# A change to a kernel

A Trainium2 kernel in raw Bass. Each change is traced through the code before it is run; then its result is given, and at the end why.

## The inputs

From the reference program:

~~~python
kernel_name = 'mk_macaron_d1_jaxref_r8_3e8491'
~~~

The reference program's inputs, by name, type and shape:

~~~text
L0_attn_x: float32 [8, 256, 256]
L0_attn_wq_idx: float32 [256, 2048]
L0_attn_wk_idx: float32 [256, 128]
L0_attn_w_iw: float32 [256, 16]
L0_attn_wq: float32 [256, 2048]
L0_attn_wk: float32 [256, 128]
L0_attn_wv: float32 [256, 128]
L0_attn_wo: float32 [2048, 256]
L0_ffn_gate_w: float32 [256, 8]
L0_ffn_w_gate: float32 [8, 256, 176]
L0_ffn_w_up: float32 [8, 256, 176]
L0_ffn_w_down: float32 [8, 176, 256]
L0_ffn_sw_gate: float32 [256, 352]
L0_ffn_sw_up: float32 [256, 352]
L0_ffn_sw_down: float32 [352, 256]
~~~

## The kernel

This version passes the check below. Parts that the changes do not touch are left out, as marked.

~~~python
import numpy as np
import concourse.bass as bass
import concourse.mybir as mybir
from collections import Counter
from contextlib import ExitStack
T = 2048
D = 256
DW = D + 2
NG = 4
GT = 512
NH = 16
NE = 8
HE = 176
NT = 39
NX = 7
BLOCK = 2432
PLACES = ([4608 + BLOCK * e for e in range(8)], [0, 2432, 4864, 8192, 10624, 13056, 16384, 18816])
ROOM = 2176
SPARE = NE * ROOM
CLEAR = 9
CLEARS = -(-(SPARE // 128 + 1) // CLEAR)
BATCHES = (((0, 1), (2, 3)), ((0, 1), (2,), (3,)))
NEG = -1e30
MARK = -3e38
SCALE = float(128) ** -0.5
EPS = 1e-5
TILES = [(b, h, 384 * b + 128 * h, 128 * (h + 1)) for b in range(2) for h in range(2)]
def order():
    def bring(*names):
        return [("bring", q) for q in names]
    def split(eh, el, *names):
        return [("split", q, eh, el) for q in names]
    def high(*names):
        return [("hi", q, "act") for q in names]
    def low(*names):
        return [("lo", q, "dve") for q in names]
    def lifts(*names):
        return [("lift", q) for q in names if q[3]]
    def centre(key, g, at, *engines):
        k = 4 // len(engines)
        return [("centre", key, g, at, eng, k * i, k) for i, eng in enumerate(engines)]
    def part(n, q):
        return ("ex", n, q // 2, q % 2)
    def scatters(n, *groups):
        return [st for r in range(2) for g in groups for st in
                [("tag", n, g)] * r + [("scatter", n, i, r) for i in range(4 * g, 4 * g + 4)]]
    def marks(n, *groups):
        return [("mark", n, g, 0) for g in groups]
    def spread(n, g, r):
        return [("scatter", n, i, r) for i in range(4 * g, 4 * g + 4)]
# ... lines 51 to 80 left out
    def prefetch(n):
        return [("fetch", n, j) for j in range(NX - 1)]
# ... lines 83 to 100 left out
    def fill1(s, late):
        if (s, late) == (1, 0):
            yield ("tables", 0)
        elif (s, late) == (2, 0):
            yield from [("zfill", 0), ("offs", 0, 7)]
        o, p, q = (0, 0, 2, 4, 6, 8, 11, 14, 16, 16)[s:s + 3]
        if late:
            yield from low(*parts[p:min(q, 9)]) + split("act", "dve", *parts[max(p, 9):max(q, 9)])
        else:
            yield from lifts(*parts[o:p])
        if (s, late) == (7, 1):
            yield from prefetch(0)
    yield from shared(0, [0, 2], fill1, 1)
    def fill2(j):
        names = [("sm", 1)] + [("wqi", k) for k in range(4)]
        if j >= 6 and j % 4 == 2:
            i = (j - 6) // 4
            if i and i <= len(names):
                yield from split("pool", "pool", names[i - 1])
            if i < len(names):
                yield from bring(names[i])
    yield from sparse(0, fill2)
    def weigh(name):
        return bring(name) + split("pool", "pool", name)
# ... lines 125 to 172 left out
    def begin_topk(g):
        left.extend((what, g, b, r) for b in range(2) for what, r in [("best", r) for r in range(4)] + [("mask", 0)])
        return [("causal", g, 0), ("causal", g, 1)]
    def drip(k):
        out = left[:k]
        del left[:k]
        return out
    nextq = [0]
    def ahead_to(U):
        while nextq[0] <= min(U, 63):
            yield ("q", nextq[0])
            nextq[0] += 1
# ... lines 185 to 347 left out
    def fill5(s, late):
        if late and s in (1, 2, 3):
            yield from sums[(0, 0, 1, 4, 6)[s]:(0, 1, 4, 6)[s]]
    yield from shared(1, [3], fill5)
    yield from sums[6:]
def buffer(key, g):
    return {"m0": (0, 1, 2, 3), "a": (1, 1, 1, 1), "q": (4, 4, 4, 4), "m1": (1, 5, 0, 6)}[key][g]
def slot(key, g):
    return {"m0": (0, 1, 2, 3), "a": (0, 1, 1, 1), "q": (0, 0, 0, 1), "m1": (4, 5, 0, 1)}[key][g]
def turned(which, g):
    return "q" if which and g in (1, 2) else "a"
def task(st):
    n, g, i = st[1:4]
    return 3 * ((0, 3, 1, 2), (0, 1, 2, 3))[n][g] + i
# ... lines 362 to 420 left out
    def __init__(self, e):
        self.e, self.had = e, {}
    def wait_ge(self, sem, value):
        if value > self.had.get(sem.name, 0):
            self.e.wait_ge(sem, value)
            self.had[sem.name] = value
def macaron_kernel(nc, x, cst_in, row_in, gw_in, wsh_in, wex_in, wqi_in, ws_in, wiw_in, wq_in, wo_in, out):
# ... lines 428 to 432 left out
    ALU = mybir.AluOpType
    ACT = mybir.ActivationFunctionType
    AX = mybir.AxisListType
# ... lines 436 to 438 left out
    with ctx:
        def sb(name, shape, dt=f32, stack=ctx):
            return stack.enter_context(nc.sbuf_tensor(name, shape, dt))
        def dram(name, shape, dt=f32):
            return nc.dram_tensor(name, shape, dt, kind="Internal").ap()
        def carve(arena, o, shape):
            v = arena[:, o:o + int(np.prod(shape))]
            if len(shape) == 2:
                v = v.rearrange("p (a b) -> p a b", b=shape[1])
            elif len(shape) == 3:
                v = v.rearrange("p (a b c) -> p a b c", b=shape[1], c=shape[2])
            return v
        def f(ap):
            return ap.bitcast(f32)
        X = sb("X", [128, 16, D])
        with ExitStack() as fs:
            XN23 = sb("XN23", [128, 2, 4, DW], f32, fs)
        with ExitStack() as fs:
            RAW = sb("RAW", [128, 31232], f32, fs)
        RT = sb("RT", [128, 7168], f32r)
        RR = sb("RR", [128, 24064], f32r)
        R1 = RR[:, 0:21504]
        RAWT, RAWR = RAW[:, 0:7168], RAW[:, 7168:31232]
        stage = sb("stage", [128, 2, 768])
# ... lines 463 to 468 left out
        SEL = sb("SEL", [128, 16, NE], bf16)
        TOT = sb("TOT", [128, 4, NE], bf16)
        XI = sb("XI", [128, 2, 16], u32)
        IDX = sb("IDX", [128, 8], u32)
# ... lines 473 to 475 left out
        PA = sb("PA", [128, 2816])
        ROW = sb("ROW", [128, 120])
        st6 = sb("st", [128, 16, 6])
        mv = sb("mv", [128, 16, 2])
        nt = sb("nt", [128, 16, 4])
        PS = [ctx.enter_context(nc.psum_tensor(f"ps{i}", [128, 512], f32)) for i in range(8)]
        XG = [dram(f"xg{n}", [SPARE + 128, DW]) for n in range(2)]
        YR = [dram(f"yr{n}", [2 * T + 128 * NT, D]) for n in range(2)]
        XN = carve(PA, 0, (4, DW))
        small = {}
        b = 4 * DW
        for name, shape in (("LG", (16, NE)), ("O1", (16, NE)), ("O2", (16, NE)), ("EX", (16, NE)), ("MS", (16, NE)),
                            ("T1", (16, NE)), ("T2", (16, NE)), ("m1", (16,)), ("m2", (16,)), ("k1", (16,)), ("m1x", (16,)),
                            ("ts8", (NE,)), ("NTI", (NE,)), ("NTF", (NE,)), ("BE", (NE,)), ("IB", (NE,)), ("DE", (NE,)),
                            ("ST2", (NE,)), ("OC", (2,)), ("MM", (NE, NE)), ("gw", (2, NE)), ("wiw", (2, NH)),
                            ("upper", (128,))):
            small[name] = carve(PA, b, shape)
            b += int(np.prod(shape))
        OFF, ROWS, CNTR = (PA[0:1, b + 40 * k:b + 40 * k + num].bitcast(i32) for k, num in enumerate((NT, NT, NE)))
        assert b + 88 <= 2816
        LG, O1, O2, EX, MS, T1, T2, m1, m2, k1, m1x, ts8, NTI, NTF, BE, IB, DE, ST2, OC, MM, gw, wiw, upper = small.values()
        less, first, wt = ROW[:, 0:64], ROW[:, 64:72], ROW[:, 72:80]
        steps, pcol, p128 = [ROW[:, 80:88], ROW[:, 88:96]], ROW[:, 96:97], ROW[:, 97:98]
        token = ROW[:, 98:114]
        class Work:
            def __init__(self, FA, RA):
                F = lambda o, *shape: carve(FA, o, shape)
                self.XF = F(1536, DW)
                self.YS = F(5 * DW, 4, D)
                self.back = F(0, 4, D)
                o = 5 * DW + 4 * D
                self.SM, self.TM = F(o, 2, GT), F(o + 1024, 2, GT)
                self.S, self.G = F(o, 2, 176), F(o + 352, 2, 256)
                self.XS = [F(DW * k + (o + 864 - 5 * DW if k > 4 else 0), DW) for k in range(NX)]
                self.GH, self.GL = carve(RA, 0, (3, GT)), carve(RA, 1536, (3, GT))
                self.XTH, self.XTL = carve(RA, 0, (3, D)), carve(RA, 768, (3, D))
                self.GTH, self.GTL = carve(RA, 1536, (2, D)), carve(RA, 2048, (2, D))
        with ExitStack() as fs:
            M0 = Work(sb("FA1", [128, 4362], f32, fs), sb("RA1", [128, 3072], f32r, fs))
        with ExitStack() as fs:
            A = lambda name, shape, dt=f32: sb(name, shape, dt, fs)
            SP = A("SP", [128, 2, 2, 384])
            W = [PA[:, 2048:2816], A("W", [128, 768])]
            PTH = R1[:, 16384:17152].rearrange("p (h n) -> p h n", h=2)
            PTL = R1[:, 17152:17920].rearrange("p (h n) -> p h n", h=2)
            OH, OL = R1[:, 17920:18432], R1[:, 18432:18944]
            QIH = R1[:, 18944:19200].rearrange("p (b n) -> p b n", b=2)
            QIL = R1[:, 19200:19456].rearrange("p (b n) -> p b n", b=2)
            QH = R1[:, 19456:20480].rearrange("p (r b n) -> p r b n", r=4, b=2)
            QL = R1[:, 20480:21504].rearrange("p (r b n) -> p r b n", r=4, b=2)
            QF = A("QF", [128, 4, 2, 128])
            KF = A("KF", [128, 2, 128])
            KH, KL = A("KH", [128, GT], f32r), A("KL", [128, GT], f32r)
            VH, VL = A("VH", [128, 4, 128], f32r), A("VL", [128, 4, 128], f32r)
            M8 = A("M8", [128, 4, 8])
            NB, SM, RC = (A(q, [128, 2, 4]) for q in ("NB", "SM", "RC"))
            R = A("R", [128, 2, 384])
            with ExitStack() as gs:
                KIH, KIL = sb("KIH", [128, GT], f32r, gs), sb("KIL", [128, GT], f32r, gs)
                IW = sb("IW", [128, 4, NH], f32, gs)
            with ExitStack() as gs:
                K2 = sb("K2", [128, 4, DW], f32, gs)
            I, IM = PA[:, 0:768], PA[:, 768:1536]
            KIF, QIF = carve(PA, 1536, (2, 128)), carve(PA, 1792, (2, 128))
        with ExitStack() as fs:
            FA = sb("FA", [128, 4362], f32, fs)
            M1 = Work(FA, sb("RA", [128, 3072], f32r, fs))
        MOE = [M0, M1]
        BLANK = [M0.XF[:, 0:DW], stage[:, 0, 0:DW]]
        IDLE = stage[:, 1, 0:256].bitcast(bf16)
        LT = [stage[0:2 * NE, 0, 0:GT], stage[0:2 * NE, 1, 256:256 + GT]]
        SHELF = [stage[:, 0, :], stage[:, 1, :]]
        NORMED = [XN, xn, XN23[:, 0], XN23[:, 1], carve(stage[:].rearrange("p a b -> p (a b)"), 0, (4, D)),
                  K2, carve(FA, 0, (4, DW))]
        BACK = [[M0.back, XN[:, :, 0:D]], [carve(RAWR, 1024 * k, (4, D)) for k in range(8)]]
        SLOTS = [(xh[:, k], xl[:, k]) for k in range(2)]
        SLOTS += [(carve(a_, o, (2, GT)), carve(a_, o + 1024, (2, GT)))
                  for a_, o in ((RT, 2064), (RT, 4112), (RT, 4608), (RR, 21504))]
        names = ["x0", "x1", "x2", "x3", "ident", "upper", "gw", "iwl", "row", "full0", "full1", *(f"raw{i}" for i in range(19)), "hi_act", "hi_pool", "lifted",
                 "lo_dve", "lo_pool", "ones", "upperb", "blank", "rstd", "xn_dve", "xn_act", "xt", "xh",
                 "ghi", "gates", "warm", "turnable", "gate", "selected", "cnt", "xi", "cntr", "offc", "offp", "off", "shifted", "expd", "raised", "idx",
                 "weights", "marked", *(f"sct{g}" for g in range(4)), "zf",
                 "gu", "gh",
                 "gl", "down", "xres", "tx", "xth", "hid", "sil", "tg", "gth", "sink", "kproj", "kf", "kh", "val",
                 "vr", "vh", "vl", "iwp", "qip", "qif", "qih", "lgp", "relu", "acc", "causal", "bias", "qp", "qf", "qh",
                 "sc", "exp", "rc", "scaled", "pt", "pth", "ov", "oh", "y", "dve", "pool",
                 *(f"bank{k}" for k in range(8)), *(f"xs{k}" for k in range(NX)), *(f"yst{k}" for k in range(4)),
                 *(f"back{k}" for k in range(8)), *(f"gain{g}" for g in range(4)), *(f"out{g}" for g in range(4))]
        S = {q: ctx.enter_context(nc.semaphore(f"s_{q}")) for q in names}
        block = ctx.enter_context(nc.Block())
        def weight(name):
            what, k = name[0], name[-1]
            if what == "sm":
                return ws_in[:, 256 * k:256 * k + 256], 256, (RR[:, 23552:24064] if k == 2 else
                                                              RT[:, 6144 + 512 * k:6656 + 512 * k])
            if what == "sh":
                return wsh_in[k], 768, (RR, RT)[name[1]][:, 1536 * k:1536 * k + 1536]
            if what == "ex":
                _, n, e, p = name
                w, o = (704, 0) if p == 0 else (512, 704)
                a = PLACES[n][e] + 2 * o
                return wex_in[e][:, o:o + w], w, RR[:, a:a + 2 * w]
            if what == "wqi":
                return wqi_in[k], 512, (RR[:, 15360 + 1024 * k:16384 + 1024 * k] if k > 5 else
                                        RT[:, 1024 * k:1024 * k + 1024])
            src, arena = {"wq": (wq_in, R1), "wo": (wo_in, R1[:, 8192:16384])}[what]
            return src[k], 512, arena[:, 1024 * k:1024 * k + 1024]
# ... lines 583 to 591 left out
        def hi_of(name):
            eng, value = upper_of[name]
            return S["hi_" + eng], value
        def lo_of(name):
            eng, value = stored[name]
            return S["lo_" + eng], value
        def span(m, q):
            return slice(4 * BATCHES[m][q][0], 4 * BATCHES[m][q][-1] + 4)
        def fetches(n, j):
            k = j % NX
            return n * len(range(k, NT, NX)) + j // NX + 1
        def stores(n, j):
            k = j % 4
            return n * len(range(k, NT, 4)) + j // 4 + 1
        def back(m, g, r):
            k = 2 * g + r
            return BACK[m][k], k, 1 + m if k < 2 else 1
        def own(name):
            return name[2] if name[0] == "sh" else 3 + 2 * name[2] + name[3]
        def room(name, w):
            if name[0] == "sh":
                o = 1536 * name[2] + 768
                return (RAWR, RAWT)[name[1]][:, o:o + 768]
            if name[0] == "ex":
                _, n, e, p = name
                o = PLACES[n][e] + (1408 if p else 0) + w
                return RAWR[:, o:o + w]
            return SHELF[landed[name][0]][:, 0:w]
        def arrived(name):
            if name[0] in ("sh", "ex"):
                return S[f"raw{own(name)}"], 16 * (name[1] + 1)
            return S[f"full{landed[name][0]}"], 16 * landed[name][1]
        GU = [st for st in stages if st[0] == "gu"]
        TURNS = {}
# ... lines 626 to 628 left out
        LOGITS = {st[1:3]: st for st in stages if st[0] == ("logits" if st[1:2] == (1,) else "unturn")}
        LAST = [[st for st in stages if st[0] == "count" and st[1] == m][-1] for m in range(2)]
        OFFS = [st for st in stages if st[0] == "offs"]
        PLACED = {(st[1], g): at[st].get("place", 0) + 1 for st in stages if st[0] == "place" for g in BATCHES[st[1]][st[2]]}
        CENTRED = {}
# ... lines 634 to 636 left out
        MARKED = {st[1:]: at[st].get("mark", 0) + 1 for st in stages if st[0] == "mark"}
        WEIGHED = {(st[1], g): at[st].get("choose", 0) + 1 for st in stages if st[0] == "choose"
                   for g in BATCHES[st[1]][st[2]]}
        def returned(m, g, r):
            return YR[m][T * r + 512 * g:T * r + 512 * g + 512, :].rearrange("(p t) d -> p t d", t=4)
        def drained(st, bank):
            return S[f"bank{bank}"], at[st].get(("bank", bank), 0) + 1
        def tm_done(c):
            if c < 0:
                return S["bank2"], 0
            return drained(GU[c], 2 + c % 2)
        def x_split(key, g):
            return [drained(*turn) for turn in TURNS[key, g]]
        def x_unread(key, g):
            if key == "m0":
                return S["gu"], 0
            if key == "a":
                return (S["gu"], (6, 24)[g]) if g < 2 else (S["qip"], 16 * g)
            if key == "q":
                return S["qp"], 16 * g
            return ((S["qip"], 64), (S["qip"], 64), (S["qp"], 48), (S["qp"], 64))[g]
        @block.tensor
        def _(e):
            t = Lane(e)
            regs = {}
            def three(o, pairs, first=True, last=True):
                seq = [q for lh, ll, rh, rl in pairs for q in ((lh, rh), (lh, rl), (ll, rh))]
                for i, (a, c) in enumerate(seq):
                    ins = e.matmul(o, a, c, start=first and i == 0, stop=last and i == len(seq) - 1,
                                   skip_group_check=True)
                return ins
            def plain(o, a, c, start=True, stop=True):
                return e.matmul(o, a, c, start=start, stop=stop, skip_group_check=True)
            def split_x(w, o, h, key, g):
                H, L = SLOTS[slot(key, g)]
                return [(w[:, o + 128 * dc:o + 128 * dc + 128], w[:, h + o + 128 * dc:h + o + 128 * dc + 128],
                         H[:, dc, :], L[:, dc, :]) for dc in range(2)]
            def narrow(bank, key, g, w, k):
                H, L = SLOTS[slot(key, g)]
                for i in range(4):
                    o, tok = 2 * k * i, slice(128 * i, 128 * i + 128)
                    for dc in range(2):
                        plain(PS[bank][:, o:o + 2 * k], H[:, dc, tok], w[:, dc, :], dc == 0, False)
                        ins = plain(PS[bank][:, o:o + k], L[:, dc, tok], w[:, dc, 0:k], False, dc == 1)
                return ins
            def products(bank, b, F, H, L, KXF, KXH, KXL):
                o, kb = PS[bank], slice(256 * b, 256 * b + 256)
                plain(o[:, 0:128], F[:, b, :], KXF[:, b, :])
                return three(o[:, 128:384], [(H[:, b, :], L[:, b, :], KXH[:, kb], KXL[:, kb])])
            for st in stages:
                kind, a, n = st[0], st[1:], at[st]
                def free(bank):
                    t.wait_ge(S[f"bank{bank}"], n.get(("bank", bank), 0))
                    t.wait_ge(S["xres"], n.get(("emptied", bank), 0))
# ... lines 691 to 706 left out
                elif kind == "logits" and a[0] == 0:
# ... lines 708 to 710 left out
                    H, L = SLOTS[slot("m0", g)]
# ... lines 712 to 731 left out
                elif kind == "count":
                    m, q, bank = a
                    groups = BATCHES[m][q]
                    o, num = 4 * groups[0], 4 * len(groups)
                    t.wait_ge(S["selected"], n.get("count", 0) + 1)
                    t.wait_ge(S["ones"], 1)
                    t.wait_ge(S["upperb"], 1)
# ... lines 739 to 743 left out
                    for i in range(num if q else 0):
                        plain(PS[bank][:, 8 * i:8 * i + 8], onesb[:], TOT[:, q, :], False, False)
                    plain(PS[bank][:, 8 * num:8 * num + 8], onesb[:], TOT[:, q + 1, :], True, True).then_inc(S["cnt"], 1)
                elif kind == "offs":
                    m, bank = a
                    t.wait_ge(S["offc"], m + 1)
                    free(bank)
                    plain(PS[bank][0:1, 0:NT], OC[0:NT, 0:1], ident[0:NT, 0:NT])
                    plain(PS[bank][0:1, 64:64 + NT], OC[0:NT, 1:2], ident[0:NT, 0:NT]).then_inc(S["offp"], 1)
                elif kind == "gu":
                    m, g, i = a
# ... lines 755 to 763 left out
                elif kind == "down":
# ... lines 765 to 767 left out
                    GH, GL = MOE[m].GH, MOE[m].GL
# ... lines 769 to 778 left out
                elif kind == "turn_x":
                    m, j = a
                    t.wait_ge(S[f"xs{j % NX}"], 16 * fetches(m, j))
                    bank = j % 2
                    free(bank)
# ... lines 784 to 787 left out
                elif kind == "hidden":
# ... lines 789 to 799 left out
                    for dc in range(2):
                        H, L = (v[:, j % 3, 128 * dc:128 * dc + 128] for v in (MOE[m].XTH, MOE[m].XTL))
# ... lines 802 to 814 left out
                elif kind == "sink":
# ... lines 816 to 819 left out
                    H, L = MOE[m].GTH[:, j % 2, :], MOE[m].GTL[:, j % 2, :]
# ... lines 821 to 825 left out
                elif kind == "project":
# ... lines 827 to 832 left out
                    H, L = SLOTS[slot(key, g)]
# ... lines 834 to 854 left out
                elif kind == "iw":
# ... lines 856 to 859 left out
                    free(1)
                    narrow(1, "a", g, wiws, NH).then_inc(S["iwp"], 1)
                elif kind in ("qi", "q"):
                    g, h = a if kind == "qi" else divmod(a[0], 16)
# ... lines 864 to 871 left out
                elif kind == "l":
# ... lines 873 to 878 left out
                    F, H, L = (QF[:, h % 4], QH[:, h % 4], QL[:, h % 4]) if g < 2 else (QIF, QIH, QIL)
# ... lines 880 to 882 left out
                elif kind == "scores":
                    U = a[0]
# ... lines 885 to 894 left out
                elif kind == "flip_p":
                    U = a[0]
# ... lines 897 to 904 left out
                elif kind == "pv":
                    U = a[0]
# ... lines 907 to 917 left out
                elif kind == "wo":
                    U = a[0]
# ... lines 920 to 939 left out
        def _(e):
            t = Lane(e)
            def copy(o, i):
                return e.activation(o, i, ACT.Copy)
            for st in stages:
# ... lines 945 to 956 left out
                elif kind == "gates":
                    t.wait_ge(S["gw"], 16)
                    copy(gws[:, :, 0:NE], gw).then_inc(S["ghi"], 1)
                    t.wait_ge(S["iwl"], 16)
                    copy(wiws[:, :, 0:NH], wiw).then_inc(S["ghi"], 1)
                elif kind == "centre" and a[3] == "act":
                    key, g, o, _, from_, num = a
                    t.wait_ge(S["rstd"], n["moments"])
                    t.wait_ge(S["xt"], n.get(("flipped", buffer(key, g)), 0))
                    if key == "a":
                        t.wait_ge(S["sct1"], 128)
# ... lines 968 to 991 left out
                elif kind == "shift":
                    r = span(*a)
                    t.wait_ge(S["shifted"], n.get("shift", 0) + 1)
                    e.activation(EX[:, r, :], EX[:, r, :], ACT.Exp).then_inc(S["expd"], 1)
                    e.activation(m2[:, r], m2[:, r], ACT.Exp).then_inc(S["raised"], 1)
                elif kind == "tm":
                    m, g, i = a
# ... lines 999 to 1002 left out
                    t.wait_ge(S["idx"], n.get("turn_x", 0))
                    e.activation(MOE[m].SM[:, s % 2, :], PS[s % 2][:, :], ACT.Silu).then_inc(S[f"bank{s % 2}"], 1)
                elif kind == "gh":
                    m, g, i = a
                    s, c = task(st), n.get("gh", 0)
                    t.wait_ge(*tm_done(c))
                    t.wait_ge(S["down"], c - 2)
                    copy(MOE[m].GH[:, s % 3, :], MOE[m].TM[:, s % 2, :]).then_inc(S["gh"], 1)
                elif kind == "turn_x":
                    m, j = a
# ... lines 1013 to 1015 left out
                    if j == 0:
                        t.wait_ge(S["down"], n["down"])
                    copy(MOE[m].XTH[:, j % 3, :], PS[j % 2][:, 0:256]).then_inc(S["xth"], 1)
                elif kind == "hidden":
                    m, j = a
# ... lines 1021 to 1023 left out
                    if j == 0:
                        t.wait_ge(*tm_done(n["tm"] - 1))
                    e.activation(MOE[m].S[:, j % 2, :], PS[2 + j % 2][:, 0:176], ACT.Silu).then_inc(S["sil"], 1)
                elif kind == "turn_g":
                    m, j = a
                    c = NT * m + j
                    t.wait_ge(S["tg"], c + 1)
                    t.wait_ge(S["sink"], c - 1)
                    copy(MOE[m].GTH[:, j % 2, :], PS[4 + j % 2][:, 0:256]).then_inc(S["gth"], 1)
                elif kind == "sink" and a[1] % 2 == 0:
                    m, j = a
                    t.wait_ge(S["sink"], NT * m + j + 1)
                    t.wait_ge(S[f"yst{j % 4}"], 16 * (stores(m, j) - 1))
                    copy(MOE[m].YS[:, j % 4, :], PS[6][:, 0:256]).then_inc(S["bank6"], 1)
                elif kind == "attention":
                    t.wait_ge(S["down"], n["down"])
# ... lines 1040 to 1045 left out
                elif kind == "project":
                    which, g = a
                    c = n.get("project", 0)
                    XF, XH = ((KIF, KIH), (KF, KH))[which]
# ... lines 1050 to 1063 left out
                elif kind in ("qi", "q"):
                    if kind == "qi":
# ... lines 1066 to 1068 left out
                        if g < 2:
                            F, H = QF[:, h % 4], QH[:, h % 4]
                            t.wait_ge(S["lgp"], 2 * (c - 3))
                        else:
                            F, H = QIF, QIH
                            t.wait_ge(S["lgp"], 2 * c)
                    else:
                        c = a[0]
                        h = c % 16
                        F, H = QF[:, h % 4], QH[:, h % 4]
# ... lines 1079 to 1084 left out
                elif kind == "l":
                    c = n.get("l", 0)
                    for b in range(2):
                        t.wait_ge(S["lgp"], 2 * c + b + 1)
                        t.wait_ge(S["acc"], 4 * c - 2 + 2 * b)
                        if b == 0:
                            t.wait_ge(S["vl"], 2 * n.get("values", 0))
                        e.activation(R[:, b, :], PS[1 + b][:, 0:384], ACT.Relu).then_inc(S[f"bank{1 + b}"], 1)
                elif kind == "scores":
                    U = a[0]
# ... lines 1095 to 1103 left out
                elif kind == "flip_p":
                    U = a[0]
# ... lines 1106 to 1109 left out
                elif kind == "pv":
                    U = a[0]
# ... lines 1112 to 1115 left out
        def _(e):
# ... lines 1117 to 1119 left out
            def then(ins):
                own[0] += 1
                ins.then_inc(S["dve"], 1)
                return own[0]
            def after(value):
                t.wait_ge(S["dve"], value)
            def tt(o, p, q, alu):
                return e.tensor_tensor(o, p, q, alu)
            def ts(o, i, p, q, o1, o2=ALU.bypass):
                return e.tensor_scalar(o, i, p, q, o1, o2) if q is not None else e.tensor_scalar(o, i, p, None, o1)
            for st in stages:
                kind, a, n = st[0], st[1:], at[st]
                def x_ready(key, g):
                    if key == "m0":
                        t.wait_ge(S[f"x{g}"], 16)
                    elif key == "a" and g:
                        t.wait_ge(S[f"gain{g}"], 32)
                    else:
                        t.wait_ge(S["xres"], whole[0 if key == "a" else "a", g])
                if kind == "blank" and a[0] == 0:
                    then(e.memset(TOT[:, 0, :], 0.0))
                    e.memset(onesb[:], 1.0).then_inc(S["ones"], 1)
                    t.wait_ge(S["upper"], 16)
                    e.tensor_copy(upperb[:], upper).then_inc(S["upperb"], 1)
                if kind == "blank":
                    m = a[0]
# ... lines 1146 to 1148 left out
                    t.wait_ge(S["row"], 16)
                    ts(BLANK[m][:, D + 1:D + 2], pcol, float(4 * T + 128 * NT), None, ALU.add).then_inc(S["blank"], 1)
                elif kind == "gates":
                    t.wait_ge(S["ghi"], 1)
                    tt(gws[:, :, NE:2 * NE], gw, f(gws[:, :, 0:NE]), ALU.subtract).then_inc(S["gates"], 1)
                    t.wait_ge(S["ghi"], 2)
                    tt(wiws[:, :, NH:2 * NH], wiw, f(wiws[:, :, 0:NH]), ALU.subtract).then_inc(S["gates"], 1)
                elif kind == "stats":
                    key, first_, num, o = a
# ... lines 1158 to 1189 left out
                elif kind == "centre" and a[3] == "dve":
                    key, g, o, _, from_, num = a
                    t.wait_ge(S["rstd"], n["moments"])
                    t.wait_ge(S["xt"], n.get(("flipped", buffer(key, g)), 0))
                    if key == "a":
                        t.wait_ge(S["sct1"], 128)
# ... lines 1196 to 1206 left out
                elif kind in ("flip", "half"):
                    key, g = a[0:2]
                    H, L = SLOTS[slot(key, g)]
# ... lines 1210 to 1212 left out
                elif kind == "unturn" or kind == "logits" and a[0] == 1:
# ... lines 1214 to 1222 left out
                    after(c)
                    tt(LG[:, 4 * g:4 * g + 4, :], LG[:, 4 * g:4 * g + 4, :], two[:, :, 1, :], ALU.add).then_inc(
                        S[f"bank{bank}"], 1)
                elif kind in ("pick", "sel"):
# ... lines 1227 to 1237 left out
                    for src, top, one in ((LG, m1, O1),) if kind == "pick" else ((MS, m2, O2),):
# ... lines 1239 to 1245 left out
                        after(c)
                        c = then(tt(one[:, r, :], T1[:, r, :], across(k1), ALU.is_equal))
                        after(c)
                        if one is O1:
                            c = then(e.scalar_tensor_tensor(MS[:, r, :], O1[:, r, :], MARK, LG[:, r, :],
                                                            ALU.mult, ALU.add))
                            after(c)
                    if kind == "pick":
                        continue
                    c = then(tt(SEL[:, r, :], O1[:, r, :], O2[:, r, :], ALU.add))
                    after(c)
                    c = then(e.tensor_reduce(ts8, SEL[:, r, :].rearrange("p t e -> p e t"), AX.X, ALU.add))
                    after(c)
                    tt(TOT[:, q + 1, :], TOT[:, q, :], ts8, ALU.add).then_inc(S["selected"], 1)
                elif kind == "place":
                    m, q, bank = a
                    groups = BATCHES[m][q]
                    o, num = 4 * groups[0], 4 * len(groups)
                    r = slice(o, o + num)
                    last = q + 1 == len(BATCHES[m])
                    starts = first.rearrange("p (o e) -> p o e", o=1).to_broadcast([128, num, NE])
                    ps = PS[bank]
                    t.wait_ge(S["cnt"], n.get("place", 0) + 1)
# ... lines 1269 to 1290 left out
                    after(c2)
                    e.tensor_copy(XI[:, 1, r], k1[:, r]).then_inc(S["xi"], 1)
                elif kind == "tables":
                    m = a[0]
# ... lines 1295 to 1315 left out
                    after(c)
                    e.tensor_scalar(OC[:, 1:2], k1[:, 0:1], p128, float(SPARE), ALU.add, ALU.min).then_inc(
                        S["offc"], 1)
                elif kind == "offs":
                    m, bank = a
                    t.wait_ge(S["offp"], m + 1)
                    if m:
                        t.wait_ge(S["hid"], NT)
                        t.wait_ge(S[f"xs{38 % NX}"], 16 * fetches(0, 38))
                    ts(OFF, PS[bank][0:1, 0:NT], float(PLACES[m][0]), None, ALU.add).then_inc(S["off"], 1)
                    e.tensor_copy(ROWS, PS[bank][0:1, 64:64 + NT]).then_inc(S[f"bank{bank}"], 1)
                elif kind == "shift":
# ... lines 1328 to 1332 left out
                    after(c)
                    tt(EX[:, r, :], LG[:, r, :], across(m1), ALU.subtract).then_inc(S["shifted"], 1)
                elif kind == "choose":
                    m = a[0]
# ... lines 1337 to 1346 left out
                    after(c)
                    c = then(ts(W2[:, 0, r], k1[:, r], 0.5, None, ALU.mult))
                    after(c)
                    t.wait_ge(S["raised"], n.get("choose", 0) + 1)
                    tt(W2[:, 1, r], W2[:, 0, r], m2[:, r], ALU.mult).then_inc(S["weights"], 1)
                elif kind == "mark":
                    m, g, r = a
                    rows = NORMED[buffer(f"m{m}", g)]
                    t.wait_ge(S["weights"], WEIGHED[m, g])
                    if r:
                        t.wait_ge(S[f"sct{g}"], 128 * m + 64)
                    c = then(e.tensor_copy(rows[:, :, D], W2[:, r, 4 * g:4 * g + 4]))
                    after(c)
                    ts(rows[:, :, D + 1], token[:, 4 * g:4 * g + 4], float(T * r), None, ALU.add).then_inc(S["marked"], 1)
                elif kind == "tm":
                    m, g, i = a
                    s, c = task(st), n.get("tm", 0)
                    bank = 2 + s % 2
                    t.wait_ge(*drained(GU[c], s % 2))
                    t.wait_ge(S["gu"], 2 * c + 2)
                    t.wait_ge(S["gl"], c - 1)
                    tt(MOE[m].TM[:, s % 2, :], MOE[m].SM[:, s % 2, :], PS[bank][:, :], ALU.mult).then_inc(
                        S[f"bank{bank}"], 1)
                elif kind == "gl":
# ... lines 1371 to 1391 left out
                elif kind == "hidden":
# ... lines 1393 to 1397 left out
                    if j == 0:
                        t.wait_ge(*tm_done(n["tm"] - 1))
                    t.wait_ge(S[f"xs{j % NX}"], 16 * fetches(m, j))
                    w = MOE[m].XS[j % NX][:, D:D + 1]
                    both = lambda v: v.rearrange("p (o c) -> p o c", o=1).to_broadcast([128, 2, 64])
# ... lines 1403 to 1413 left out
                elif kind == "sink" and a[1] % 2 == 1:
                    m, j = a
                    t.wait_ge(S["sink"], NT * m + j + 1)
                    t.wait_ge(S[f"yst{j % 4}"], 16 * (stores(m, j) - 1))
                    e.tensor_copy(MOE[m].YS[:, j % 4, :], PS[7][:, 0:256]).then_inc(S["bank7"], 1)
                elif kind == "sum":
                    m, g, r = a[0:3]
# ... lines 1421 to 1423 left out
                    t.wait_ge(S[f"back{k}"], 16 * fill)
                    t.wait_ge(S["xres"], max(wrote.get(4 * g + i, 0) for i in rows))
                    tt(xs, xs, src[:, rows[0]:rows[-1] + 1, :], ALU.add).then_inc(S["xres"], 1)
                    for i in rows:
                        wrote[4 * g + i] = n["xres"] + 1
# ... lines 1429 to 1436 left out
                elif kind == "project":
                    which, g = a
                    c = n.get("project", 0)
                    XH, XL = ((KIH, KIL), (KH, KL))[which]
# ... lines 1441 to 1455 left out
                elif kind == "iw":
# ... lines 1457 to 1460 left out
                    after(c)
                    tt(IW[:], IW[:], two[:, :, 1, :], ALU.add).then_inc(S["bank1"], 1)
                elif kind in ("qi", "q"):
                    if kind == "qi":
                        g, h = a
                        H, L = (QH[:, h % 4], QL[:, h % 4]) if g < 2 else (QIH, QIL)
                        t.wait_ge(S["qih"], 16 * g + h + 1)
                    else:
                        H, L = QH[:, a[0] % 4], QL[:, a[0] % 4]
# ... lines 1470 to 1516 left out
                elif kind == "scores":
                    U = a[0]
# ... lines 1519 to 1532 left out
                elif kind == "scale":
                    U = a[0]
# ... lines 1535 to 1538 left out
                elif kind == "flip_p":
                    U = a[0]
# ... lines 1541 to 1544 left out
                elif kind == "pv":
                    U = a[0]
                    t.wait_ge(S["oh"], U + 1)
                    tt(OL, PS[5][:, :], f(OH), ALU.subtract).then_inc(S["bank5"], 1)
                elif kind == "wo" and a[0] % 16 >= 14:
                    U = a[0]
# ... lines 1551 to 1557 left out
        def _(e):
            t = Lane(e)
            own = [0]
            def then(ins):
                own[0] += 1
                ins.then_inc(S["pool"], 1)
                t.wait_ge(S["pool"], own[0])
            for st in stages:
                kind, a, n = st[0], st[1:], at[st]
                if kind == "warm" and not n.get("warm", 0):
                    e.memset(stage[:, 1, 0:256], 1.0).then_inc(S["warm"], 1)
                elif kind == "split":
                    name, eh, el = a
                    _, w, dst = weight(name)
                    if eh == "pool":
                        t.wait_ge(*arrived(name))
                        if name[0] in ("sm", "wqi"):
                            t.wait_ge(S["gu"], 18 if name in (("sm", 0), ("wqi", 4), ("wqi", 5)) else 12)
                            t.wait_ge(S["sink"], NT if name in (("wqi", 6), ("wqi", 7), ("sm", 2)) else 0)
                            for g in range(4):
                                t.wait_ge(S[f"sct{g}"], 128)
# ... lines 1579 to 1591 left out
                elif kind == "scatter":
# ... lines 1593 to 1599 left out
                    t.wait_ge(S["marked"], MARKED.get((m, g, r), 0))
                    e.indirect_dma_start(
                        out=XG[m], out_offset=bass.IndirectOffsetOnAxis(ap=XI[:, r, i:i + 1], axis=0),
                        in_=NORMED[buffer(f"m{m}", g)][:, i % 4, :], in_offset=None).then_inc(S[f"sct{g}"], 16)
                elif kind == "turn_x":
                    m, j = a
                    t.wait_ge(S[f"xs{j % NX}"], 16 * fetches(m, j))
                    if j >= 8:
                        t.wait_ge(S[f"yst{j % 4}"], 16 * stores(m, j - 8))
                    e.tensor_scalar(IDX[:, j % 8:j % 8 + 1], pcol, float(2 * T + 128 * j), MOE[m].XS[j % NX][:, D + 1:DW],
                                    ALU.add, ALU.min).then_inc(S["idx"], 1)
                elif kind == "sink":
                    m, j = a
                    t.wait_ge(S["idx"], NT * m + j + 1)
                    t.wait_ge(*drained(st, 6 + j % 2))
                    e.indirect_dma_start(
                        out=YR[m], out_offset=bass.IndirectOffsetOnAxis(ap=IDX[:, j % 8:j % 8 + 1], axis=0),
                        in_=MOE[m].YS[:, j % 4, :], in_offset=None).then_inc(S[f"yst{j % 4}"], 16)
                elif kind == "gain":
                    m, g, r = a
# ... lines 1620 to 1639 left out
                elif kind == "scale":
                    U = a[0]
# ... lines 1642 to 1650 left out
        def _(e):
# ... lines 1652 to 1661 left out
            for st in stages:
# ... lines 1663 to 1677 left out
                elif kind == "clear":
                    t.wait_ge(S["blank"], 2)
                    k, num = a[0], min(CLEAR, SPARE // 128 + 1 - CLEAR * a[0])
                    rows = XG[1][128 * CLEAR * k:128 * (CLEAR * k + num), :].rearrange("(k p) d -> p k d", p=128)
                    e.dma_start(rows, BLANK[1].rearrange("p (o d) -> p o d", o=1).to_broadcast([128, num, DW])).then_inc(
                        S["zf"], 16)
                elif kind == "zfill":
# ... lines 1685 to 1692 left out
                elif kind == "fetch":
# ... lines 1694 to 1698 left out
                    if j >= NX:
                        t.wait_ge(S["tx"], NT * m + j - NX + 1)
                        t.wait_ge(S["idx"], NT * m + j - NX + 1)
                        t.wait_ge(*drained(("hidden", m, j - NX), 2 + (j - NX) % 2))
                    elif j > 4:
                        t.wait_ge(S["gl"], n["gl"])
                    row = e.value_load(ROWS[0:1, j:j + 1], min_val=0, max_val=SPARE)
                    e.dma_start(MOE[m].XS[j % NX], XG[m][bass.ds(row, 128), :]).then_inc(S[f"xs{j % NX}"], 16)
                elif kind == "read":
                    m, g, r = a
# ... lines 1709 to 1723 left out
def kernel(**inputs):
# ... lines 1725 to 1729 left out
    def halves(w):
        return w.reshape(2, 128, w.shape[1]).transpose(1, 0, 2)
    def shared(w):
        w = _np.concatenate([w, _np.zeros((D, 32), w.dtype)], axis=1)
        return halves(w).reshape(128, 2, 3, 128).transpose(2, 0, 1, 3).reshape(3, 128, 256)
    down = _np.concatenate([a["ffn_sw_down"], _np.zeros((32, D), a["ffn_sw_down"].dtype)], axis=0).reshape(3, 128, D)
    wsh = _np.concatenate([shared(a["ffn_sw_gate"]), shared(a["ffn_sw_up"]), down], axis=2)
    def by_pairs(w):
        return halves(w).reshape(128, 2, 8, 2, 128).transpose(2, 0, 3, 1, 4).reshape(8, 128, 512)
# ... lines 1739 to 1765 left out
    for name in arrays:
        arrays[name] = _np.ascontiguousarray(arrays[name])
        args.append(nc.dram_tensor(name, arrays[name].shape, _mybir.dt.from_np(arrays[name].dtype),
                                   kind="ExternalInput").ap())
    args.append(nc.dram_tensor("out_0", (T, D), _mybir.dt.float32, kind="ExternalOutput").ap())
# ... lines 1771 to 1774 left out
~~~

## The check

Each version is built for the chip and then run in the instruction-level simulator with its race detector on. The run must end, and the outputs must be finite and agree with the reference within bounds. A version can fail by a data race, a semaphore race, a deadlock, NaN or inf, wrong values, a read of memory that it has not written, or a refusal by the build. The simulator fills memory that was never written with NaN and refuses most reads of bytes that still belong to an earlier tile.

## Change 1, to the kernel above

~~~diff
--- before.py
+++ after.py
@@ -5,7 +5,7 @@
 from contextlib import ExitStack
 T = 2048
 D = 256
-DW = D + 2
+DW = 272
 NG = 4
 GT = 512
 NH = 16
@@ -486,14 +486,14 @@
         b = 4 * DW
         for name, shape in (("LG", (16, NE)), ("O1", (16, NE)), ("O2", (16, NE)), ("EX", (16, NE)), ("MS", (16, NE)),
                             ("T1", (16, NE)), ("T2", (16, NE)), ("m1", (16,)), ("m2", (16,)), ("k1", (16,)), ("m1x", (16,)),
-                            ("ts8", (NE,)), ("NTI", (NE,)), ("NTF", (NE,)), ("BE", (NE,)), ("IB", (NE,)), ("DE", (NE,)),
+                            ("NTI", (NE,)), ("NTF", (NE,)), ("BE", (NE,)), ("IB", (NE,)), ("DE", (NE,)),
                             ("ST2", (NE,)), ("OC", (2,)), ("MM", (NE, NE)), ("gw", (2, NE)), ("wiw", (2, NH)),
                             ("upper", (128,))):
             small[name] = carve(PA, b, shape)
             b += int(np.prod(shape))
         OFF, ROWS, CNTR = (PA[0:1, b + 40 * k:b + 40 * k + num].bitcast(i32) for k, num in enumerate((NT, NT, NE)))
         assert b + 88 <= 2816
-        LG, O1, O2, EX, MS, T1, T2, m1, m2, k1, m1x, ts8, NTI, NTF, BE, IB, DE, ST2, OC, MM, gw, wiw, upper = small.values()
+        LG, O1, O2, EX, MS, T1, T2, m1, m2, k1, m1x, NTI, NTF, BE, IB, DE, ST2, OC, MM, gw, wiw, upper = small.values()
         less, first, wt = ROW[:, 0:64], ROW[:, 64:72], ROW[:, 72:80]
         steps, pcol, p128 = [ROW[:, 80:88], ROW[:, 88:96]], ROW[:, 96:97], ROW[:, 97:98]
         token = ROW[:, 98:114]
@@ -511,7 +511,7 @@
                 self.XTH, self.XTL = carve(RA, 0, (3, D)), carve(RA, 768, (3, D))
                 self.GTH, self.GTL = carve(RA, 1536, (2, D)), carve(RA, 2048, (2, D))
         with ExitStack() as fs:
-            M0 = Work(sb("FA1", [128, 4362], f32, fs), sb("RA1", [128, 3072], f32r, fs))
+            M0 = Work(sb("FA1", [128, 5 * DW + 3072], f32, fs), sb("RA1", [128, 3072], f32r, fs))
         with ExitStack() as fs:
             A = lambda name, shape, dt=f32: sb(name, shape, dt, fs)
             SP = A("SP", [128, 2, 2, 384])
@@ -527,18 +527,18 @@
             KF = A("KF", [128, 2, 128])
             KH, KL = A("KH", [128, GT], f32r), A("KL", [128, GT], f32r)
             VH, VL = A("VH", [128, 4, 128], f32r), A("VL", [128, 4, 128], f32r)
-            M8 = A("M8", [128, 4, 8])
+            M8 = carve(stage[:, 1, :], 576, (4, 8))
             NB, SM, RC = (A(q, [128, 2, 4]) for q in ("NB", "SM", "RC"))
             R = A("R", [128, 2, 384])
             with ExitStack() as gs:
                 KIH, KIL = sb("KIH", [128, GT], f32r, gs), sb("KIL", [128, GT], f32r, gs)
-                IW = sb("IW", [128, 4, NH], f32, gs)
+                IW = carve(stage[:, 1, :], 512, (4, NH))
             with ExitStack() as gs:
                 K2 = sb("K2", [128, 4, DW], f32, gs)
             I, IM = PA[:, 0:768], PA[:, 768:1536]
             KIF, QIF = carve(PA, 1536, (2, 128)), carve(PA, 1792, (2, 128))
         with ExitStack() as fs:
-            FA = sb("FA", [128, 4362], f32, fs)
+            FA = sb("FA", [128, 5 * DW + 3072], f32, fs)
             M1 = Work(FA, sb("RA", [128, 3072], f32r, fs))
         MOE = [M0, M1]
         BLANK = [M0.XF[:, 0:DW], stage[:, 0, 0:DW]]
@@ -550,7 +550,7 @@
         BACK = [[M0.back, XN[:, :, 0:D]], [carve(RAWR, 1024 * k, (4, D)) for k in range(8)]]
         SLOTS = [(xh[:, k], xl[:, k]) for k in range(2)]
         SLOTS += [(carve(a_, o, (2, GT)), carve(a_, o + 1024, (2, GT)))
-                  for a_, o in ((RT, 2064), (RT, 4112), (RT, 4608), (RR, 21504))]
+                  for a_, o in ((RT, 8 * DW), (RT, 8 * DW + 2048), (RT, 4608), (RR, 21504))]
         names = ["x0", "x1", "x2", "x3", "ident", "upper", "gw", "iwl", "row", "full0", "full1", *(f"raw{i}" for i in range(19)), "hi_act", "hi_pool", "lifted",
                  "lo_dve", "lo_pool", "ones", "upperb", "blank", "rstd", "xn_dve", "xn_act", "xt", "xh",
                  "ghi", "gates", "warm", "turnable", "gate", "selected", "cnt", "xi", "cntr", "offc", "offp", "off", "shifted", "expd", "raised", "idx",
@@ -1254,9 +1254,9 @@
                         continue
                     c = then(tt(SEL[:, r, :], O1[:, r, :], O2[:, r, :], ALU.add))
                     after(c)
-                    c = then(e.tensor_reduce(ts8, SEL[:, r, :].rearrange("p t e -> p e t"), AX.X, ALU.add))
+                    c = then(e.tensor_reduce(T1[:, o, :], SEL[:, r, :].rearrange("p t e -> p e t"), AX.X, ALU.add))
                     after(c)
-                    tt(TOT[:, q + 1, :], TOT[:, q, :], ts8, ALU.add).then_inc(S["selected"], 1)
+                    tt(TOT[:, q + 1, :], TOT[:, q, :], T1[:, o, :], ALU.add).then_inc(S["selected"], 1)
                 elif kind == "place":
                     m, q, bank = a
                     groups = BATCHES[m][q]
@@ -1566,6 +1566,8 @@
                 kind, a, n = st[0], st[1:], at[st]
                 if kind == "warm" and not n.get("warm", 0):
                     e.memset(stage[:, 1, 0:256], 1.0).then_inc(S["warm"], 1)
+                    for k in range(4):
+                        then(e.memset(NORMED[k][:, :, D + 2:DW], 0.0))
                 elif kind == "split":
                     name, eh, el = a
                     _, w, dst = weight(name)
@@ -1606,7 +1608,7 @@
                     t.wait_ge(S[f"xs{j % NX}"], 16 * fetches(m, j))
                     if j >= 8:
                         t.wait_ge(S[f"yst{j % 4}"], 16 * stores(m, j - 8))
-                    e.tensor_scalar(IDX[:, j % 8:j % 8 + 1], pcol, float(2 * T + 128 * j), MOE[m].XS[j % NX][:, D + 1:DW],
+                    e.tensor_scalar(IDX[:, j % 8:j % 8 + 1], pcol, float(2 * T + 128 * j), MOE[m].XS[j % NX][:, D + 1:D + 2],
                                     ALU.add, ALU.min).then_inc(S["idx"], 1)
                 elif kind == "sink":
                     m, j = a
~~~

### Trace

1. Hunks in order.
- `DW` 258 to 272: rows of XN, xn, XN23, K2, XS, XF, BLANK, XG.
- `ts8` leaves `small`.
- FA1 and FA become `5 * DW + 3072`.
- M8 moves to `stage[:, 1, 576:608]`, IW to `stage[:, 1, 512:576]`.
- The two RT slots start at `8 * DW` and `8 * DW + 2048`.
- The sel sum goes through `T1[:, o, :]`.
- Pool zeroes columns 258:272 of NORMED[0..3].
- The IDX scalar is `D + 1:D + 2`.

2. Layout of PA. b starts at 1088. LG 1088, O1 1216, O2 1344, EX 1472, MS 1600, T1 1728, T2 1856, m1 1984, m2 2000, k1 2016, m1x 2032, NTI 2048, ST2 2088, OC 2096, MM 2098, gw 2162, wiw 2178, upper 2210, end 2338. 2338 + 88 = 2426, so the assert holds. m1x ends exactly at 2048, where `W[0]` begins. What newly falls under W[0] is NTI to ST2. Does anything write them while attention still uses W[0]? OC, written in "tables", was at 2048 before, so tables 1 already wrote inside W[0]. `starts` in "place" comes from the ROW constant `first`. Whether anything but "tables" uses NTI to ST2 is partly in omitted lines; the printed ones show no other user.

3. FA. o = 1360 + 1024 = 2384; TM ends at 2384 + 2048 = 4432 = 5·272 + 3072. XS[0..4] fill 0:1360 and YS is 1360:2384. XS[5] is 3248:3520 and XS[6] 3520:3792, after G's end at 3248. XF is 1536:1808, inside YS as before and clear of XS[4]. All in bounds.

4. RT. XN23 is 8·272 = 2176 words and shares RT's start through the freed stack. Slot 2 is 2176:4224, slot 3 is 4224:6272. Can a wqi split overwrite a slot too soon? Task order from `(0, 3, 1, 2)` is groups 0, 2, 3, 1. Group 2 (slot 2) is done at gu 12, group 3 (slot 3) at gu 18. wqi3 covers 3072:4096 and waits for 12: slot 2 only. wqi4 (4096:5120) waits for 18, as does sm0 (6144:6656), whose overlap with slot 3 grows to 128 words. wqi2 touches XN23 up to 2176, and all four `sct` waits at 128 stand before it. The line `18 if name in (("sm", 0), ("wqi", 4), ("wqi", 5)) else 12` closes this.

5. `T1[:, o, :]`. The is_equal reading T1 is followed by `after(c)`, then the SEL add, then another `after(c)`; only then does the reduce write T1. Its reader also stands behind `after(c)`. Shape is [128, 8] for an integer o. Where o is bound for "sel" lies in omitted lines; "place" binds it as `4 * groups[0]`, at most 12 of 16.

6. IW and M8 in stage half 1. Shelved weights have w at most 512 (wqi, wq, wo), so columns 0:512. NORMED[4] covers flattened 0:1024, meaning half 1, 0:256. IDLE is 0:256. LT[1] is 256:768, and overlaps both, but it belongs to the layer-0 logits, since layer 1 goes straight from "logits" to DVE. DVE consumed those results long before "iw". No live overlap is visible.

7. Pool memsets. `then` waits for each, and the scatters reading those rows are Pool's own later issues. Columns 258:272 are disjoint from `rows[:, :, D]` and `D + 1`. fp32 SBUF memset on GpSimd is legal. The IDX operand is [128, 1] again. Clean.

8. What do the scatters now read? `in_=NORMED[buffer(f"m{m}", g)][:, i % 4, :]` reads all 272 columns. For m = 0 the buffers are 0..3, all zeroed. For m = 1 they are 1, 5, 0, 6. Buffer 1 (xn) was zeroed. Buffer 0 (XN in PA) was zeroed and later overlaid by I and IM, hence written. Buffer 6 is FA 0:1088, lying over SP and FA1's XS area, written earlier.

9. Buffer 5 is K2, which no memset covers. Its columns D and D+1 come from "mark", columns 0:D from "centre". Columns 258:272 hold whatever lies below. Adding the stack from its common base in words: SP 1536, W 768 (2304), QF 1024 (3328), KF 256 (3584), KH and KL 1024 (4608), VH and VL 1024 (5632), NB, SM, RC 24 (5656), R 768 (6424). M8 no longer counts. KIH and KIL occupy 6424:7448. K2 occupies 6424:7512.

10. Pad ranges inside K2: 258:272, 530:544, 802:816, 1074:1088. The first three lie in KIH and KIL, written by the key projection. The fourth is absolute 7498:7512. FA1 + RA1 end at 4432 + 3072 = 7504, so GL's last chunk covers 7498:7504. FA + RA end at 7504 too. Who writes 7504:7512? IW at KIL's end would have covered offsets 1024:1088 of the same stack, precisely up to K2's end, but this diff moves it to stage. RAW overlays RT and RR (31232 = 7168 + 24064), not this region. No printed tensor reaches those 8 words.

11. Did the kernel before have this? There K2 had 1032 words with all 258 columns written, so no pad was ever read. Now the scatters ("scatter", 1, 7, r), group 1 with i % 4 = 3, read `K2[:, 3, 264:272]`, 32 bytes per partition, unwritten. A coarser alignment of the small tensors would move K2 further out, not in. The centre lines are partly left out; a write beyond D there is not shown.

12. Other pads: BLANK[m] is read over 272 columns by zfill and clear. Its memset is in omitted lines; whether it covers 258:272 cannot be told.

13. Space: K2's stack tops at 7512 where IW's stack topped at 7544 before, and xn grows by 56, so the net is about +24 words. The full total cannot be formed, since several tensors are in omitted lines.

14. Weighing: orderings, slots and views close. The fault found is the uncleared tail of K2, read by layer 1's scatter of group 1 on every schedule. The pads never enter arithmetic, so values would stay right, and the outcome rests on the simulator objecting to the DMA's read of unwritten bytes. The forecast is a read of never-written memory, with some doubt over unseen allocations.

Verdict before the run: it reads memory that it has not written, or goes out of bounds (chance of passing: 40 in 100).

### Result

The version read memory that it had not written, or went out of bounds.

~~~text
RuntimeError: Attempt to read data for sbuf tensor K2 (id: 46) accessed memory that's potentially conflicting with
  - KIH (line 441, 
~~~

## Trying a fix

Steps 9 and 10 found K2's uncleared pads. The cut message objects to K2 over KIH, though: written bytes of KIH do not count as K2's, so step 10's first three pads fail too. FA over SP has the same slip. Layer 1 must clear each pad before marking.

~~~diff
--- before.py
+++ after.py
@@ -1356,4 +1356,6 @@
                     if r:
                         t.wait_ge(S[f"sct{g}"], 128 * m + 64)
+                    if m and not r:
+                        then(e.memset(rows[:, :, D + 2:DW], 0.0))
                     c = then(e.tensor_copy(rows[:, :, D], W2[:, r, 4 * g:4 * g + 4]))
                     after(c)
~~~

The memset writes all four pads of K2 and of FA as their own bytes. The following `after(c)` counts it before `marked` lets a scatter go. The wait on `weights` likely puts it after the centring, and so after the last uses of KIH, KIL and SP. The new risks are one more `dve` increment per group, should a left-out line count them, and a later fault that this one hid. No space is added, so a pass is likely. Chance of passing: 80 in 100.

The patched version passed the check.

The run confirms that clearing the pads under the reading tensor's name cures the fault; the patched version was not run on a chip. "Layer 1 must clear each pad" is too wide: xn (buffer 1) keeps its first zeroing, and XN (buffer 0) is part of PA, written as such, so two of the four memsets are spare. No run tested the FA clear alone. That centring comes first was inferred partly from left-out lines.

## Why change 1 failed

The rule is the check's own: most reads of bytes that still belong to an earlier tile are refused, whatever values they hold, and this DMA's read of its source is one of them. Before the change, rows had 258 columns: "mark" wrote D and D + 1 and centring likely wrote 0:D (its lines are partly left out), so no column was left over.

On a chip (not run) stale words would travel to XG and back as unused padding; the printed readers of XS take columns D and D + 1 only. So likely only the checker objects, and on a chip the added clear would change only the values of that padding.

The trace in hindsight. Steps 8 to 11 reached the right tensor, read and missing memset, but by the wrong bytes. Step 10 passes over three pads because they lie in "KIH and KIL, written by the key projection"; row 0's pad, words 6682:6696 in its own count, is inside KIH at 6424:6936. The 8 words at 7504:7512, its chosen fault, are in the last row, and the printed part of the message names KIH instead.

Step 8 passes buffer 6 as "written earlier", although FA's pads also lie over older tensors; the patched version clears them. Step 6 gives `NORMED[4]` the flattened words 0:1024, which is half 1, 0:256. That is below column 512, so IW and M8 stay clear of it. Step 12 rested on left-out lines; the patched version leaves BLANK unchanged and passes, which settles it for the check.

To carry over. When a row is widened with padding and a DMA moves whole rows, list every buffer that serves as source and find a write of its pad through the tensor that the buffer belongs to (any view of that tensor will do, as PA's for XN); data left by an earlier tensor on the same bytes does not count for the checker.
